# A change to a kernel

A Trainium2 kernel in raw Bass. Each change is traced through the code before it is run; then its result is given, and at the end why.

## The inputs

The reference program's inputs, by name, type and shape:

~~~text
x: float32 [4, 512, 512]
itok_BxS_13_99985: int32 [4, 512]
ctx_2048: float32 [4, 512, 512]
g_xattn: float32 [2]
g_ffn: float32 [2]
L0_ffn_shared_w1: float32 [2, 512, 352]
L0_ffn_shared_b1: float32 [2, 352]
L0_ffn_shared_w2: float32 [2, 352, 512]
L0_ffn_shared_b2: float32 [2, 512]
L0_ffn_routed_w1: float32 [16, 512, 352]
L0_ffn_routed_b1: float32 [16, 352]
L0_ffn_routed_w2: float32 [16, 352, 512]
L0_ffn_routed_b2: float32 [16, 512]
L0_ffn_centroids: float32 [16, 512]
L0_ffn_bias: float32 [16]
L1_xattn_Wq: float32 [512, 512]
L1_xattn_Wk: float32 [512, 512]
L1_xattn_Wv: float32 [512, 512]
L1_ffn_ln_gamma: float32 [512]
L1_ffn_ln_beta: float32 [512]
L1_ffn_spline_bases: float32 [64, 8, 16]
L1_ffn_spline_slopes: float32 [64, 8, 16]
L1_ffn_output_scale: float32 [64]
~~~

## The kernel

This version passes the check below. Parts that the changes do not touch are left out, as marked.

~~~python
import numpy as np
import concourse.bass as bass
from concourse import mybir
from contextlib import ExitStack
f32 = mybir.dt.float32
f16 = mybir.dt.float16
i32 = mybir.dt.int32
u32 = mybir.dt.uint32
ALU = mybir.AluOpType
ACT = mybir.ActivationFunctionType
AX = mybir.AxisListType
P = 128
BATCH, SEQ, D = 4, 512, 512
TOK = BATCH * SEQ
NT = TOK // P
KD = D // P
E1, RANGE1, TOP1 = 4, 25000 // 4, 3
FF, FB = 352, 3
FLAST = FF - 2 * P
NS, NR, KR = 2, 16, 4
NH, HD = 32, 16
GRID, NTILE, DSL, NCL = 16, 64, 8, 8
# ... lines 23 to 30 stand in the diff
    def __init__(self, half, parity):
        self.half, self.p = half, parity
        self.n = half * 2 + parity
    def back(self, k):
        q = self.p - k
        return It(self.half + (q // 2), q % 2)
# ... lines 37 to 39 left out
    def back(self, k):
        return Single(self.n - k)
class Sync:
    def __init__(self, nc):
        self.nc, self.sems, self.phase = nc, {}, 0
    def sem(self, name):
        if name not in self.sems:
            self.sems[name] = self.nc.alloc_semaphore(f"{name}_{self.phase}")
        return self.sems[name]
# ... lines 49 to 52 left out
    def done(self, ins, name):
        ins.then_inc(self.sem(name), 1)
    def moved(self, ins, name, it):
        ins.then_inc(self.sem(f"{name}{it.p}"), 16)
    def wait(self, eng, name, it, each=1):
        self.reach(eng, name, it, (it.n + 1) * each)
    def wait_moved(self, eng, name, it, each=1):
        self.reach(eng, f"{name}{it.p}", it, (it.half + 1) * (16 * each))
# ... lines 61 to 65 left out
    def static(self, eng):
        eng.sem_inc(self.sem("spare_" + eng_name(eng)), 1)
# ... lines 68 to 72 left out
    def start(self, it):
        if self.k and self.per is None:
            self.per = self.k
        assert self.per is None or self.k in (0, self.per)
        self.it, self.k = it, 0
# ... lines 78 to 86 left out
def pipeline(eng, n, stages, unroll=2):
# ... lines 88 to 112 left out
def build(nc, a, out):
    with ExitStack() as ctx:
        S = Sync(nc)
        def sb(mem, name, shape, dt=f32):
            return mem.enter_context(nc.sbuf_tensor("sb_" + name, shape, dt))
        def ps(mem, name, shape, dt=f32):
            return mem.enter_context(nc.psum_tensor("ps_" + name, shape, dt))
        def dram(name, shape, dt=f32):
# ... lines 121 to 131 stand in the diff
            "x2": dram("x2", (TOK, D)),
            "sign": dram("sign", (D,)),
        }
        K = {
            "ident": sb(ctx, "ident", [P, P], f16),
            "tri": sb(ctx, "tri", [P, P], f16),
            "ones": sb(ctx, "ones", [P, P], f16),
            "iota": sb(ctx, "iota", [P, 16]),
# ... lines 140 to 147 stand in the diff
            "iotan": sb(ctx, "iotan", [1, N2]),
        }
        with ExitStack() as mem:
            W, W1, W2 = KD * D, KD * FF, FB * D
# ... lines 152 to 162 left out
        for phase in (phase_routed, phase_queries):
            phase(nc, S, sb, ps, a, R, K)
# ... lines 165 to 171 stand in the diff
    cum = [sb(mem, tag + f"cum{i}", [P, e]) for i in range(2)]
# ... lines 173 to 196 left out
    if row is not None:
# ... lines 198 to 203 stand in the diff
    line(v.tensor_tensor(posi, pos, sp[:, :], ALU.subtract))
def phase_setup(nc, S, sb, ps, a, R, K, part):
    with ExitStack() as mem:
# ... lines 207 to 210 left out
        tot = sb(mem, "tot", [P, E1, NT])
        inc = [sb(mem, f"inc{i}", [P, E1, NT]) for i in range(2)]
# ... lines 213 to 219 stand in the diff
        pp = ps(mem, "pp", [P, 2, E1 * NT])
        W = KD * D
# ... lines 222 to 225 left out
        blk = mem.enter_context(nc.Block())
        @blk.sync
        def _(e):
# ... lines 229 to 231 left out
                e.dma_start(t[:, :], a["c_" + name]).then_inc(S.sem("su_consts"), 16)
# ... lines 233 to 244 stand in the diff
            line.start(It(0, 0))
            line(v.memset(zero[:, :], 0), "su_zero")
# ... lines 247 to 273 left out
                v.tensor_copy(toks[i][:, :], K["tok"][:, i:i + 1])
# ... lines 275 to 278 left out
        def _(e):
            e.wait_ge(S.sem("su_consts"), 16 * 6)
            e.wait_ge(S.sem("su_onehot"), 1)
            o = oh[:, :, :].rearrange("p e t -> p (e t)")
            e.matmul(pp[:, 0, :], K["tri"][:, :], o, start=True, stop=True)
            e.matmul(pp[:, 1, :], K["ones"][:, :], o, start=True, stop=True).then_inc(S.sem("su_count"), 1)
        @blk.scalar
        def _(e):
            e.wait_ge(S.sem("su_gates"), 16)
            e.activation(K["gate"][:, 0:4], g4[:, :], ACT.Tanh).then_inc(S.sem("su_tanh"), 1)
            e.wait_ge(S.sem("su_tanh"), 1)
            e.activation(K["gate"][:, 4:5], K["gate"][:, 0:1], ACT.Copy, scale=UNSCALE)
            e.activation(K["gate"][:, 5:6], K["gate"][:, 1:2], ACT.Copy, scale=1.0 / SA)
            e.activation(K["gate"][:, 6:7], K["gate"][:, 1:2], ACT.Copy, scale=UNSCALE)
            load_split(S, None, e, None, jobs, stage, "su")
# ... lines 294 to 300 stand in the diff
            e.wait_ge(S.sem("su_scatter"), 16 * NT)
def split_jobs(S, jobs, stage, tag):
    def load(e, n):
        src, hi, lo, cols = jobs[n]
        it = It(n // 2, n % 2)
# ... lines 306 to 308 left out
        src, hi, lo, cols = jobs[n]
        it = It(n // 2, n % 2)
# ... lines 311 to 313 left out
        src, hi, lo, cols = jobs[n]
        it = It(n // 2, n % 2)
# ... lines 316 to 333 left out
    line(v.tensor_scalar(T["xs"][it.p][:, :], x, T["mv"][:, 0:1], T["rs"][:, :], ALU.subtract, ALU.mult), tag + "xs")
def pool_rstd(e, S, T, K, tag, it):
    S.wait(e, tag + "var", it)
    S.done(e.tensor_tensor(T["rstd"][:, :], T["ve"][:, :], K["mhalf"][:, :], ALU.pow), tag + "rstd")
def transposes(e, dst, src, ident, n):
    for j in range(n):
        last = e.transpose(dst[:, j, :], src[:, j * P:(j + 1) * P], ident)
# ... lines 341 to 353 left out
def key_stages(nc, S, sb, ps, mem, R, K, part):
    W = KD * D
# ... lines 356 to 365 left out
        def store(it):
            S.wait(e, "kyvt", it)
            S.static(e)
            S.moved(e.dma_start(R["vst"][bass.ds(it.n, 1)].rearrange("a p c -> (a p) c"), vt[it.p][:, :]), "kyvout", it)
            S.wait(e, "kylo", it)
            S.static(e)
            S.moved(e.dma_start(R["kst"][bass.ds(it.n * P, P), :], kp[it.p][:, :]), "kykout", it)
# ... lines 373 to 395 left out
    def init(line, v):
        line(v.memset(vt[0][:, :], 1.0))
        line(v.memset(vt[1][:, :], 1.0), "ky_init")
# ... lines 399 to 430 left out
def phase_layer1(nc, S, sb, ps, a, R, K, part, shared):
    with ExitStack() as mem:
        ch, cl = part["ctx"]
        idx = [sb(mem, f"l1idx{i}", [P, 1], i32) for i in range(2)]
        x = [sb(mem, f"l1x{i}", [P, D]) for i in range(2)]
        T = {"st": sb(mem, "l1st", [P, 6]), "mv": sb(mem, "l1mv", [P, 2]), "ve": sb(mem, "l1ve", [P, 1]),
             "rstd": sb(mem, "l1rstd", [P, 1]), "rs": sb(mem, "l1rs", [P, 1]),
             "xs": [sb(mem, f"l1xs{i}", [P, D]) for i in range(2)]}
        xhl = [sb(mem, f"l1xhl{i}", [P, 2 * D], f16) for i in range(2)]
        xT = [sb(mem, f"l1xT{i}", [P, 2 * KD, P], f16) for i in range(2)]
# ... lines 441 to 446 left out
        pT = ps(mem, "l1pT", [P, 2 * KD, P], f16)
        pP = [ps(mem, f"l1pP{i}", [P, KD * P]) for i in range(2)]
        pY = ps(mem, "l1pY", [P, D])
        W = KD * D
        W1, W2 = KD * FF, FB * D
# ... lines 452 to 455 left out
        load, high_part, low_part = split_jobs(S, jobs, stage, "sh")
        keys = key_stages(nc, S, sb, ps, mem, R, K, part)
        blk = mem.enter_context(nc.Block())
        @blk.sync
        def _(e):
            def indices(it):
                S.wait_moved(e, "l1gather", it.back(2))
                S.static(e)
                S.moved(e.dma_start(idx[it.p][:, :], R["list1"][bass.ds(it.n * P, P), :]), "l1idx", it)
            def store(it):
                S.wait(e, "l1y", it)
                S.static(e)
                S.moved(e.dma_start(R["y1s"][bass.ds(it.n * P, P), :], y[it.p][:, :]), "l1store", it)
            pipeline(e, N1, [(indices, 0), (store, 6)] + keys["sync"](e) + spread_out(e, load, jobs, 1))
# ... lines 470 to 476 stand in the diff
                S.wait_moved(e, "l1idx", it)
                S.wait(e, "l1xs", it.back(2))
                S.static(e)
                S.moved(e.indirect_dma_start(
                    out=x[it.p][:, :], out_offset=None, in_=a["x"],
                    in_offset=bass.IndirectOffsetOnAxis(ap=idx[it.p][:, :], axis=0)), "l1gather", it)
            pipeline(e, N1, [(lambda it: pool_rstd(e, S, T, K, "l1", it), 1), (gather, 0)] + keys["gpsimd"](e))
        @blk.scalar
        def _(e):
            e.wait_ge(S.sem("ky_init"), 1)
            def yout(it):
                S.wait(e, "l1mm2", it)
                S.wait_moved(e, "l1store", it.back(2))
# ... lines 490 to 521 left out
                low(v.tensor_tensor(xhl[it.p][:, D:], T["xs"][it.p][:, :], xhl[it.p][:, 0:D], ALU.subtract), "l1xl")
# ... lines 523 to 527 left out
            def hidden(it):
                back.start(it)
                S.wait(v, "l1sq", it)
                S.wait(v, "l1hh", it.back(2))
                back(v.tensor_tensor(h[it.p][:, :], sg[it.p][:, :], sq[it.p][:, :], ALU.mult), "l1h")
                S.wait(v, "l1hh", it)
                back(v.tensor_tensor(hl[it.p][:, :], h[it.p][:, :], hh[it.p][:, :], ALU.subtract), "l1hl")
# ... lines 535 to 563 left out
def split_terms(first, second, blocks):
    return [(x, w, k) for k in range(blocks) for x, w in ((first[0], second[0]), (first[0], second[1]), (first[1], second[0]))]
def phase_shared(nc, S, sb, ps, a, R, K, shared):
    W1, W2 = KD * FF, FB * D
    with ExitStack() as mem:
        w1, w2, cen = shared["w1"], shared["w2"], shared["cen"]
        b1r = sb(mem, "shb1r", [P, NS * FB])
        b1 = sb(mem, "shb1", [P, NS * FB])
# ... lines 572 to 583 stand in the diff
        xhl = [sb(mem, f"shxhl{i}", [P, 2 * D], f16) for i in range(2)]
        xT = [sb(mem, f"shxT{i}", [P, 2 * KD, P], f16) for i in range(2)]
# ... lines 586 to 588 left out
        xo = [sb(mem, f"shxo{i}", [P, D]) for i in range(2)]
        sig = [sb(mem, f"shsig{i}", [P, NR]) for i in range(2)]
        sc = sb(mem, "shsc", [P, NR])
        top = sb(mem, "shtop", [P, 8])
# ... lines 593 to 595 left out
        m = [sb(mem, f"shm{i}", [P, NR], f16) for i in range(2)]
# ... lines 597 to 603 stand in the diff
        pH = [ps(mem, f"shpH{i}", [P, FB * P]) for i in range(NS)]
        pY = [ps(mem, f"shpY{i}", [P, D]) for i in range(2)]
        pR = ps(mem, "shpR", [P, NR])
        pC = ps(mem, "shpC", [P, 2, NR])
        blk = mem.enter_context(nc.Block())
        @blk.sync
        def _(e):
            e.dma_start(b1r[:, :], a["sb1"]).then_inc(S.sem("sh_small"), 16)
            e.dma_start(bias[:, :], bass.AP(a["bias"].tensor, 0, [[0, P], [1, NR]])).then_inc(S.sem("sh_small"), 16)
            def load(it):
# ... lines 614 to 616 left out
            def store_norm(it):
# ... lines 618 to 629 stand in the diff
        def _(e):
            def gather(it):
# ... lines 632 to 637 left out
                S.moved(e.indirect_dma_start(
                    out=y1[it.p][:, :], out_offset=None, in_=R["y1s"],
                    in_offset=bass.IndirectOffsetOnAxis(ap=pidx[it.p][:, :], axis=0)), "shgather", it)
# ... lines 641 to 654 stand in the diff
                S.wait(e, "shr1", it.back(2))
# ... lines 656 to 659 left out
            for p in range(2):
                S.wait_moved(e, "shscatter", It(NT // 2 - 1, p), KR)
# ... lines 662 to 692 left out
        def _(v):
# ... lines 694 to 701 left out
            stats, front, low, rt, back, last_, fin = (Line(S, v, f"shdve{i}") for i in range(7))
            def spread(it):
                stats.start(it)
                S.wait(v, "shx1", it)
                row_stats(stats, v, S, T, x1[it.p][:, :], "sh")
# ... lines 707 to 713 stand in the diff
                S.wait(v, "shxh", it)
                low(v.tensor_tensor(xhl[it.p][:, D:], T["xs"][it.p][:, :], xhl[it.p][:, 0:D], ALU.subtract), "shxl")
            def choose(it):
# ... lines 717 to 726 left out
                with nc.allow_low_precision(reason="sums of at most one one"):
                    rt(v.tensor_reduce(m[it.p][:, :], oh[it.p][:, :, :].rearrange("p k e -> p e k"), AX.X, ALU.add), "shm")
# ... lines 729 to 736 stand in the diff
                last_(v.tensor_tensor(pos[:, :], pC[:, 0, :], base[:, :], ALU.add))
# ... lines 738 to 745 stand in the diff
                S.wait(v, "shhh", it)
                S.wait(v, "shdown", it.back(2))
                back(v.tensor_tensor(hl[it.p][:, :, :], h[it.p][:, :, :], hh[it.p][:, :, :], ALU.subtract), "shhl")
            def finish(it):
# ... lines 750 to 757 stand in the diff
            tail = Line(S, v, "shtail")
            tail.start(It(0, 0))
# ... lines 760 to 766 stand in the diff
                S.wait(e, "shxT", it)
                S.wait(e, "shsig", it.back(1))
                xs = (xT[it.p][:, 0:KD, :], xT[it.p][:, KD:, :])
                terms = split_terms(xs, cen, KD)
# ... lines 771 to 787 left out
            def down(it):
                S.wait(e, "shhl", it)
                S.wait(e, "shxo", it.back(2))
# ... lines 791 to 802 left out
def phase_routed(nc, S, sb, ps, a, R, K):
    W1, W2 = KD * FF, FB * D
    EW = 2 * (W1 + W2)
    NP = 4
# ... lines 807 to 834 stand in the diff
                at = expert(n)[1]
                S.wait(e, "rohi", it.back(2), 2)
                S.moved(e.dma_start(raw[:, bass.ds(at, W1)], a["rw1"][bass.ds(n, 1)].rearrange("e p c -> (e p) c")), "roraw", it)
                S.moved(e.dma_start(raw[:, bass.ds(at + W1, W2)], a["rw2"][bass.ds(n, 1)].rearrange("e p c -> (e p) c")), "roraw", it)
            def small(it):
                for j, (src, cols, at, _, _) in enumerate(pieces):
                    n = (it.n - direct) * 2 * NP + j
# ... lines 842 to 881 stand in the diff
                S.wait(e, "rolo", it.back(2), 2)
# ... lines 883 to 886 left out
            def small(it):
                for j, (src, cols, at, o, _) in enumerate(pieces):
# ... lines 889 to 891 left out
                        e.wait_ge(S.sem("rolo"), 2 * (it.n - 1))
# ... lines 893 to 934 stand in the diff
                    v.wait_ge(S.sem("rohi"), it.n * 2 + i + 1)
                    S.done(v.scalar_tensor_tensor(wt[:, bass.ds(to + o + cols, cols)], raw[:, bass.ds(at + x, cols)], SW,
                                                  wt[:, bass.ds(to + o, cols)], ALU.mult, ALU.subtract), "rolo")
            def small(it):
                for j, (src, cols, at, o, half) in enumerate(pieces):
                    v.wait_ge(S.sem("roph"), (it.n - direct) * 2 * NP + j + 1)
                    o = it.n * EW + o
# ... lines 942 to 1001 stand in the diff
             "xs": [sb(mem, f"quxs{i}", [P, D]) for i in range(2)]}
        xhl = [sb(mem, f"quxhl{i}", [P, 2 * D], f16) for i in range(2)]
        xT = [sb(mem, f"quxT{i}", [P, 2 * KD, P], f16) for i in range(2)]
# ... lines 1005 to 1009 left out
        pT = [ps(mem, f"qupT{i}", [P, 2 * KD, P], f16) for i in range(2)]
        pQ = [ps(mem, f"qupQ{i}", [P, D]) for i in range(2)]
        jobs = [(a["wqT"], wq[0][:, :], wq[1][:, :], W)]
        blk = mem.enter_context(nc.Block())
        @blk.sync
        def _(e):
            load_split(S, e, None, None, jobs, stage, "qw")
# ... lines 1017 to 1023 stand in the diff
                S.moved(e.dma_start(R["x2"][bass.ds(it.n * P, P), :], x2[it.p][:, :]), "quxout", it)
            def store(it):
                S.wait(e, "qulo", it)
                S.static(e)
                S.moved(e.dma_start(R["qst"][bass.ds(it.n * P, P), :], qp[it.p][:, :]), "ququt", it)
            pipeline(e, NT, [(load, 0), (store_x, 1), (store, 6)])
            for p in range(2):
                S.wait_moved(e, "quxout", It(NT // 2 - 1, p))
# ... lines 1032 to 1053 stand in the diff
            def high(it):
# ... lines 1055 to 1074 left out
        def _(v):
            load_split(S, None, None, v, jobs, stage, "qw")
# ... lines 1077 to 1089 stand in the diff
                row_stats(stats, v, S, T, x2[it.p][:, :], "qu")
# ... lines 1091 to 1125 left out
def phase_attention(nc, S, sb, ps, a, R, K, out):
    G = NH // 4
    NG = BATCH * G
    with ExitStack() as keep:
        o = sb(keep, "o", [P, NT * D])
        ident = sb(keep, "ident32", [P, P])
        oh = sb(keep, "laoh", [P, NT * NTILE])
        xs = sb(keep, "laxs", [P, NT * DSL])
        lo, hi = sb(keep, "lalo", [P, NT]), sb(keep, "lahi", [P, NT])
        kept = (oh, xs, lo, hi)
        with ExitStack() as mem:
# ... lines 1137 to 1148 left out
            def _(e):
                e.dma_start(ident[:, :], a["c_ident32"]).then_inc(S.sem("at_ident"), 16)
# ... lines 1151 to 1204 left out
            def _(e):
                pipeline(e, NG, choice["gpsimd"](e))
# ... lines 1207 to 1245 left out
    oh, xs, lo, hi = kept
# ... lines 1247 to 1252 left out
    xin = sb(mem, "laxin", [P, D])
# ... lines 1254 to 1326 left out
            one(v.scalar_tensor_tensor(x3[:, :], o[:, bass.ds(t.n * D, D)], K["gate"][:, 2:3], xin[:, :],
                                       ALU.mult, ALU.add), "lax3")
# ... lines 1329 to 1334 left out
            two(v.scalar_tensor_tensor(o[:, bass.ds(t.n * D, D)], z[:, :], K["gate"][:, 3:4], x3[:, :], ALU.mult, ALU.add))
# ... lines 1336 to 1364 left out
def phase_last(nc, S, sb, ps, a, R, K, o, ident, kept, out):
    BIG = 1e30
    oh, xs, lo, hi = kept
    with ExitStack() as mem:
# ... lines 1369 to 1388 left out
        pH = [ps(mem, f"lapH{i}", [P, 1024], f16)[:, 0:P] for i in range(2)]
        pT = [[ps(mem, f"lapT{i}{j}", [P, 512]) for j in range(2)] for i in range(2)]
        blk = mem.enter_context(nc.Block())
        TG = DSL * GRID
# ... lines 1393 to 1404 left out
        def _(e):
            e.wait_ge(S.sem("ladelta"), 1)
            finish(e, 1)
        @blk.sync
        def _(e):
# ... lines 1410 to 1413 left out
            def store(it):
                e.wait_ge(S.sem(f"lares{it.p}"), it.half + 1)
                S.static(e)
                S.moved(e.dma_start(out[bass.ds(it.n * P, P), :], o[:, bass.ds(it.n * D, D)]), "laout", it)
            pipeline(e, NT, [(store, 0)])
            for p in range(2):
                S.wait_moved(e, "laout", It(NT // 2 - 1, p))
        @blk.scalar
        def _(e):
            def turn(it):
                S.wait(e, "laH", it)
                S.wait(e, "laT", it.back(2))
                S.done(e.activation(ohT[it.p][:, :], pH[it.p], ACT.Copy), "laohT")
            pipeline(e, NT // 2, [(turn, 0)])
# ... lines 1428 to 1478 left out
            tail(v.tensor_scalar(osc[:, :], osc[:, :], K["gate"][:, 3:4], None, ALU.mult))
# ... lines 1480 to 1483 left out
        def _(e):
            for i in range(2):
                e.wait_ge(S.sem(f"laext{i}"), 1)
                e.transpose(pE[:, i, :], ext[i][:, :], ident[:, :]).then_inc(S.sem("laE"), 1)
            for i in range(2):
                e.wait_ge(S.sem("lacol1"), 1)
                e.transpose(pB[:, i, :], colb[i][:, :], ident[0:NTILE, 0:NTILE]).then_inc(S.sem("laB"), 1)
# ... lines 1491 to 1496 left out
            def look(it):
                S.wait(e, "laohT", it)
                S.wait(e, "lapick", it.back(2))
                for j in range(2):
                    r = slice(NTILE * j, NTILE * j + NTILE)
                    last = e.matmul(pT[it.p][j][:, 0:2 * TG + 1], ohT[it.p][r, :], tab[r, :], start=True, stop=True)
                S.done(last, "laT")
            pipeline(e, NT // 2, [(turn, 0), (look, 1)])
def layout(x, itok, ctx, gx, gf, sw1, sb1, sw2, sb2, rw1, rb1, rw2, rb2, cen, bias, wq, wk, wv,
           gamma, beta, bases, slopes, oscale):
    def rows(w):
        w = w.reshape(w.shape[:-2] + (w.shape[-2] // P, P, w.shape[-1]))
        return np.ascontiguousarray(np.swapaxes(w, -3, -2)).reshape(w.shape[:-3] + (P, -1))
    def second(w, b):
        z = np.zeros(w.shape[:-2] + (FB * P - FF - 1, w.shape[-1]), w.dtype)
        return rows(np.concatenate([w, b[..., None, :], z], axis=-2))
    def column(b):
        z = np.zeros(b.shape[:-1] + (FB * P - FF,), b.dtype)
        b = np.concatenate([b, z], axis=-1)
        return np.ascontiguousarray(b.reshape(-1, P).T)
# ... lines 1517 to 1519 left out
    return {
        "x": x.reshape(TOK, D),
        "ids": np.ascontiguousarray(itok.reshape(NT, P).T),
# ... lines 1523 to 1529 stand in the diff
        "gamma": gamma.reshape(1, D), "beta": beta.reshape(1, D),
# ... lines 1531 to 1534 left out
        "c_tri": (rowi[:, None] < rowi[None, :]).astype(np.float16),
# ... lines 1536 to 1541 stand in the diff
    import concourse.bacc as bacc
# ... lines 1543 to 1557 left out
~~~

## The check

Each version is built for the chip and then run in the instruction-level simulator with its race detector on. The run must end, and the outputs must be finite and agree with the reference within bounds. A version can fail by a data race, a semaphore race, a deadlock, NaN or inf, wrong values, a read of memory that it has not written, or a refusal by the build. The simulator fills memory that was never written with NaN and refuses most reads of bytes that still belong to an earlier tile.

## Change 1, to the kernel above

~~~diff
--- before.py
+++ after.py
@@ -23,8 +23,10 @@
 EPS = 1e-5
 EPS_RMS = 1e-6
 CAP = TOK
-N1 = NT + E1
-N2 = NT * KR + NR
+N1 = NT + E1 - 1
+N2 = NT * KR + NR - 1
+LIST2 = NR * CAP + (N2 + 1) * P
+ROWS = TOK + P
 SA, SW = 16.0, 64.0
 UNSCALE = 1.0 / (SA * SW)
 class It:
@@ -121,11 +123,11 @@
             return nc.dram_tensor(name, shape, dt).ap()
         R = {
             "list1": dram("list1", (N1 * P, 1), i32),
-            "list2": dram("list2", (NR * CAP + N2 * P, 1), i32),
+            "list2": dram("list2", (LIST2, 2), i32),
             "y1s": dram("y1s", (N1 * P, D)),
-            "xn2": dram("xn2", (TOK, 2 * D), f16),
-            "x2a": dram("x2a", (TOK, D)),
-            "ys": dram("ys", (N2 * P, D)),
+            "xn2": dram("xn2", (ROWS, 2 * D), f16),
+            "x2a": dram("x2a", (ROWS, D)),
+            "x2b": dram("x2b", (ROWS, D)),
             "kst": dram("kst", (TOK, 4 * D), f16),
             "vst": dram("vst", (NT, P, NH * (HD + 1))),
             "qst": dram("qst", (TOK, 4 * D), f16),
@@ -140,8 +142,6 @@
             "tok": sb(ctx, "tok", [P, NT], i32),
             "gate": sb(ctx, "gate", [P, 8]),
             "pos1": sb(ctx, "pos1", [P, NT], i32),
-            "pos2": sb(ctx, "pos2", [P, NT * KR], i32),
-            "g2f": sb(ctx, "g2f", [P, NT * KR]),
             "tab1": sb(ctx, "tab1", [1, N1], i32),
             "tab2": sb(ctx, "tab2", [1, 2, N2], i32),
             "mhalf": sb(ctx, "mhalf", [P, 1]),
@@ -165,7 +165,7 @@
             S.clear()
         phase_attention(nc, S, sb, ps, a, R, K, out)
 def make_table(line, v, mem, sb, tag, e, n, count, K, expert, row, pos, posi):
-    cols = pos.shape[1]
+    cols = pos.shape[1] if posi is not None else 1
     gt = sb(mem, tag + "gt", [P, e, 16])
     lim = sb(mem, tag + "lim", [P, 16])
     nt = sb(mem, tag + "nt", [P, e])
@@ -198,6 +198,8 @@
         line(v.tensor_tensor(ge[:, :, :], ge[:, :, :], bcast(skip[0:1, 0:1], [(0, n), (1, e)]), ALU.mult))
         line(v.tensor_reduce(st[:, :], ge[:, :, :], AX.X, ALU.add))
         line(v.scalar_tensor_tensor(row, K["iotan"][0:1, 0:n], float(P), st[:, :], ALU.mult, ALU.add))
+    if posi is None:
+        return
     line(v.tensor_tensor(gp[:, :, :], bcast(pos, [(1, cols), (0, e)]), bcast(end[:, 0:1], [(0, cols), (1, e)]), ALU.is_ge))
     line(v.tensor_tensor(gp[:, :, :], gp[:, :, :], bcast(skip[:, 0:1], [(0, cols), (1, e)]), ALU.mult))
     line(v.tensor_reduce(sp[:, :], gp[:, :, :], AX.X, ALU.add))
@@ -213,7 +215,7 @@
         pos = sb(mem, "pos", [P, E1, NT])
         sel = sb(mem, "sel", [P, E1, NT])
         posf = sb(mem, "posf", [P, NT])
-        zero = sb(mem, "zero", [P, (NR * CAP + N2 * P) // P], i32)
+        zero = sb(mem, "zero", [P, D], i32)
         posb = [sb(mem, f"posb{i}", [P, 1], i32) for i in range(NT)]
         toks = [sb(mem, f"toks{i}", [P, 1], i32) for i in range(NT)]
         g4 = sb(mem, "g4", [P, 4])
@@ -233,12 +235,15 @@
             e.dma_start(ids[:, :], a["ids"]).then_inc(S.sem("su_ids"), 16)
             e.dma_start(g4[:, :], bass.AP(a["gates"].tensor, 0, [[0, P], [1, 4]])).then_inc(S.sem("su_gates"), 16)
             e.wait_ge(S.sem("su_zero"), 1)
-            for name in ("list1", "list2"):
-                rows = R[name].shape[0]
-                e.dma_start(R[name].rearrange("(p c) o -> p (c o)", p=P), zero[:, 0:rows // P])\
-                    .then_inc(S.sem("su_list0"), 16)
+            e.dma_start(R["list1"].rearrange("(p c) o -> p (c o)", p=P), zero[:, 0:N1]).then_inc(S.sem("su_list0"), 16)
+            e.dma_start(R["list2"].rearrange("(p c) o -> p (c o)", p=P), a["c_list2"]).then_inc(S.sem("su_list2"), 16)
+            for name in ("x2a", "x2b"):
+                e.dma_start(R[name][TOK:, :], zero[:, :].bitcast(f32)).then_inc(S.sem("su_dummy"), 16)
+            e.dma_start(R["xn2"][TOK:, :], zero[:, :].bitcast(f16)).then_inc(S.sem("su_dummy"), 16)
             load_split(S, e, None, None, jobs, stage, "su")
-            e.wait_ge(S.sem("su_list0"), 32)
+            e.wait_ge(S.sem("su_list0"), 16)
+            e.wait_ge(S.sem("su_list2"), 16)
+            e.wait_ge(S.sem("su_dummy"), 48)
         @blk.vector
         def _(v):
             line = Line(S, v, "su_dve")
@@ -294,7 +299,7 @@
         @blk.gpsimd
         def _(e):
             e.wait_ge(S.sem("su_pos"), 1)
-            e.wait_ge(S.sem("su_list0"), 32)
+            e.wait_ge(S.sem("su_list0"), 16)
             for i in range(NT):
                 e.indirect_dma_start(out=R["list1"], out_offset=bass.IndirectOffsetOnAxis(ap=posb[i][:, :], axis=0),
                                      in_=toks[i][:, :], in_offset=None).then_inc(S.sem("su_scatter"), 16)
@@ -470,7 +475,7 @@
             for p in range(2):
                 S.wait_moved(e, "kyvout", It(NT // 2 - 1, p))
                 S.wait_moved(e, "kykout", It(NT // 2 - 1, p))
-                S.wait_moved(e, "l1store", It(N1 // 2 - 1, p))
+                S.wait_moved(e, "l1store", It((N1 - 1 - p) // 2, p))
         @blk.gpsimd
         def _(e):
             def gather(it):
@@ -572,12 +577,12 @@
         bias = sb(mem, "shbias", [P, NR])
         base = sb(mem, "shbase", [P, NR])
         pidx = [sb(mem, f"shpidx{i}", [P, 1], i32) for i in range(2)]
-        tokb = [sb(mem, f"shtok{i}", [P, 1], i32) for i in range(2)]
+        entry = [sb(mem, f"shentry{i}", [P, KR, 2], i32) for i in range(2)]
         posb = [sb(mem, f"shposb{i}", [P, KR], i32) for i in range(2)]
         xin = [sb(mem, f"shxin{i}", [P, D]) for i in range(2)]
         y1 = [sb(mem, f"shy1{i}", [P, D]) for i in range(2)]
         x1 = [sb(mem, f"shx1{i}", [P, D]) for i in range(2)]
-        r1 = sb(mem, "shr1", [P, NT * D])
+        r1 = [sb(mem, f"shr1{i}", [P, D]) for i in range(2)]
         T = {"st": sb(mem, "shst", [P, 6]), "mv": sb(mem, "shmv", [P, 2]), "ve": sb(mem, "shve", [P, 1]),
              "rstd": sb(mem, "shrstd", [P, 1]), "rs": sb(mem, "shrs", [P, 1]),
              "xs": [sb(mem, f"shxs{i}", [P, D]) for i in range(2)]}
@@ -597,7 +602,6 @@
         pos = sb(mem, "shpos", [P, NR])
         pk = sb(mem, "shpk", [P, KR, NR])
         pf = sb(mem, "shpf", [P, KR])
-        pos2f = sb(mem, "shpos2f", [P, NT * KR])
         gs = sb(mem, "shgs", [P, 1])
         gr = sb(mem, "shgr", [P, 1])
         pT = [ps(mem, f"shpT{i}", [P, 2 * KD, P], f16) for i in range(2)]
@@ -618,12 +622,17 @@
                 S.wait(e, "shxl", it)
                 S.static(e)
                 S.moved(e.dma_start(R["xn2"][bass.ds(it.n * P, P), :], xhl[it.p][:, :]), "shxnout", it)
+            def store_residual(it):
+                S.wait(e, "shr1", it)
+                S.static(e)
+                S.moved(e.dma_start(R["x2b"][bass.ds(it.n * P, P), :], r1[it.p][:, :]), "shr1out", it)
             def store(it):
                 S.wait(e, "shxo", it)
                 S.static(e)
                 S.moved(e.dma_start(R["x2a"][bass.ds(it.n * P, P), :], xo[it.p][:, :]), "shstore", it)
-            pipeline(e, NT, [(load, 0), (store_norm, 2), (store, 6)])
+            pipeline(e, NT, [(load, 0), (store_norm, 2), (store_residual, 2), (store, 6)])
             for p in range(2):
+                S.wait_moved(e, "shr1out", It(NT // 2 - 1, p))
                 S.wait_moved(e, "shstore", It(NT // 2 - 1, p))
                 S.wait_moved(e, "shxnout", It(NT // 2 - 1, p))
         @blk.gpsimd
@@ -641,14 +650,14 @@
             def scatter(it):
                 S.wait_moved(e, "shscatter", it.back(2), KR)
                 S.static(e)
-                S.done(e.tensor_copy(tokb[it.p][:, :], K["tok"][:, bass.ds(it.n, 1)]), "shtokb")
+                S.done(e.tensor_copy(entry[it.p][:, :, 0], K["tok"][:, bass.ds(it.n, 1)].to_broadcast((P, KR))), "shtokb")
                 S.wait(e, "shtokb", it)
                 S.wait(e, "shposb", it)
                 S.static(e)
                 for k in range(KR):
                     S.moved(e.indirect_dma_start(
                         out=R["list2"], out_offset=bass.IndirectOffsetOnAxis(ap=posb[it.p][:, k:k + 1], axis=0),
-                        in_=tokb[it.p][:, :], in_offset=None), "shscatter", it)
+                        in_=entry[it.p][:, k, :], in_offset=None), "shscatter", it)
             def first_residual(it):
                 S.wait_moved(e, "shgather", it)
                 S.wait_moved(e, "shxin", it)
@@ -707,7 +716,8 @@
             def norm(it):
                 front.start(it)
                 normed(front, v, S, T, x1[it.p][:, :], "sh", it)
-                front(v.scalar_tensor_tensor(r1[:, bass.ds(it.n * D, D)], T["xs"][it.p][:, :], K["gate"][:, 5:6],
+                S.wait_moved(v, "shr1out", it.back(2))
+                front(v.scalar_tensor_tensor(r1[it.p][:, :], T["xs"][it.p][:, :], K["gate"][:, 5:6],
                                              x1[it.p][:, :], ALU.mult, ALU.add), "shr1")
             def parts(it):
                 low.start(it)
@@ -729,8 +739,9 @@
                 rt(v.tensor_reduce(gs[:, :], top[:, 0:KR], AX.X, ALU.add))
                 rt(v.tensor_scalar(gs[:, :], gs[:, :], 1e-8, None, ALU.max))
                 rt(v.reciprocal(gr[:, :], gs[:, :]))
-                rt(v.tensor_scalar(K["g2f"][:, bass.ds(it.n * KR, KR)], top[:, 0:KR],
-                                   gr[:, :], K["gate"][:, 1:2], ALU.mult, ALU.mult))
+                S.wait_moved(v, "shscatter", it.back(2), KR)
+                rt(v.tensor_scalar(entry[it.p][:, :, 1].bitcast(f32), top[:, 0:KR],
+                                   gr[:, :], K["gate"][:, 6:7], ALU.mult, ALU.mult))
             def place(it):
                 last_.start(it)
                 S.wait(v, "shcount", it)
@@ -738,8 +749,6 @@
                 last_(v.tensor_tensor(base[:, :], pC[:, 1, :], base[:, :], ALU.add), "shbase")
                 last_(v.tensor_tensor(pk[:, :, :], oh[it.p][:, :, :], bcast(pos[:, 0:1], [(0, KR), (1, NR)]), ALU.mult))
                 last_(v.tensor_reduce(pf[:, :], pk[:, :, :], AX.X, ALU.add))
-                last_(v.tensor_copy(pos2f[:, bass.ds(it.n * KR, KR)], pf[:, :]))
-                S.wait_moved(v, "shscatter", it.back(2), KR)
                 last_(v.tensor_copy(posb[it.p][:, :], pf[:, :]), "shposb")
             def hidden(it):
                 back.start(it)
@@ -750,8 +759,7 @@
                 fin.start(it)
                 S.wait(v, "shdown", it)
                 S.wait_moved(v, "shstore", it.back(2))
-                fin(v.scalar_tensor_tensor(xo[it.p][:, :], pY[it.p][:, :], K["gate"][:, 6:7], r1[:, bass.ds(it.n * D, D)],
-                                           ALU.mult, ALU.add), "shxo")
+                fin(v.tensor_scalar(xo[it.p][:, :], pY[it.p][:, :], K["gate"][:, 6:7], None, ALU.mult), "shxo")
             pipeline(v, NT, [(spread, 2), (finish, 6), (norm, 2), (place, 5), (parts, 2),
                              (choose, 4), (hidden, 4)])
             v.wait_ge(S.sem("shbase"), NT)
@@ -760,7 +768,7 @@
             cnt = sb(mem, "shcnt", [P, NR])
             tail(v.scalar_tensor_tensor(cnt[:, :], K["iota"][:, :], -float(CAP), base[:, :], ALU.mult, ALU.add))
             make_table(tail, v, mem, sb, "t2", NR, N2, cnt[:, :], K, K["tab2"][0:1, 0, :], K["tab2"][0:1, 1, :],
-                       pos2f[:, :], K["pos2"][:, :])
+                       None, None)
         @blk.tensor
         def _(e):
             def up(it):
@@ -807,28 +815,26 @@
     with ExitStack() as mem:
         wt = sb(mem, "rowt", [P, NR * EW], f16)
         raw = wt[:, :].bitcast(f32)
-        b1 = sb(mem, "rob1", [P, FF])
+        b1 = sb(mem, "rob1", [P, NR * FB])
         piece = [sb(mem, f"ropiece{i}", [P, W2 // NP]) for i in range(2)]
-        last_row = R["list2"].shape[0] - P
         direct = NR - 2
         pieces = [("rw1", W1 // NP, c, c, W1) for c in range(0, W1, W1 // NP)]
         pieces += [("rw2", W2 // NP, c, 2 * W1 + c, W2) for c in range(0, W2, W2 // NP)]
-        idx = [sb(mem, f"roidx{i}", [P, 1], i32) for i in range(2)]
+        entry = sb(mem, "roentry", [P, N2, 2], i32)
         xg = [sb(mem, f"roxg{i}", [P, 2 * D], f16) for i in range(2)]
         xT = [sb(mem, f"roxT{i}", [P, 2 * KD, P], f16) for i in range(2)]
-        h = sb(mem, "roh", [P, FF + 1])
-        hhl = [sb(mem, f"rohhl{i}", [P, 2, FF + 2], f16) for i in range(2)]
-        hT = sb(mem, "rohT", [P, 2 * FB, P], f16)
-        y = sb(mem, "roy", [P, D])
+        h = sb(mem, "roh", [P, FB * P])
+        hhl = [sb(mem, f"rohhl{i}", [P, 2, FB * P], f16) for i in range(2)]
+        y = [sb(mem, f"roy{i}", [P, D]) for i in range(2)]
         pT = [ps(mem, f"ropT{i}", [P, 2 * KD, P], f16) for i in range(2)]
-        pH = [ps(mem, f"ropH{i}", [P, FF]) for i in range(2)]
-        pUw = ps(mem, "ropU", [P, FB * P])
-        pU = pUw[:, :].bitcast(f16).rearrange("p (b n) -> p b n", n=P)
+        pH = [ps(mem, f"ropH{i}", [P, FB * P]) for i in range(2)]
         pY = [ps(mem, f"ropY{i}", [P, D]) for i in range(2)]
         halves = ((0, 0, W1), (2 * W1, W1, W2))
         blk = mem.enter_context(nc.Block())
         def expert(n):
             return n * EW, (n + 2) * (EW // 2)
+        def look(e, it):
+            return e.value_load(K["tab2"][0:1, 0, bass.ds(it.n, 1)], min_val=0, max_val=NR - 1)
         @blk.sync
         def _(e):
             def weights(n, it):
@@ -842,40 +848,39 @@
                     if n >= 2:
                         e.wait_ge(S.sem("ropl"), n - 1)
                     e.dma_start(piece[j % 2][:, 0:cols], a[src][it.n][:, at:at + cols]).then_inc(S.sem(f"ropiece{j % 2}"), 16)
-            def indices(it):
-                row = e.value_load(K["tab2"][0:1, 1, bass.ds(it.n, 1)], min_val=0, max_val=last_row)
-                S.wait_moved(e, "rogather", it.back(2))
-                S.static(e)
-                S.moved(e.dma_start(idx[it.p][:, :], R["list2"][bass.ds(row, P), :]), "roidx", it)
-            def store(it):
-                S.wait(e, "roy", it)
-                S.static(e)
-                S.moved(e.dma_start(R["ys"][bass.ds(it.n * P, P), :], y[:, :]), "rostore", it)
-            def bias(it):
-                ex = e.value_load(K["tab2"][0:1, 0, bass.ds(it.n, 1)], min_val=0, max_val=NR - 1)
-                S.wait(e, "robias", it.back(1))
-                S.static(e)
-                e.dma_start(b1[:, :], a["rb1"][bass.ds(ex, 1), :].to_broadcast((P, FF))).then_inc(S.sem("rob1"), 16)
-            ahead = 1
+            def entries(it):
+                row = e.value_load(K["tab2"][0:1, 1, bass.ds(it.n, 1)], min_val=0, max_val=LIST2 - P)
+                S.moved(e.dma_start(entry[:, bass.ds(it.n, 1), :].rearrange("p n c -> p (n c)"), R["list2"][bass.ds(row, P), :]),
+                        "roentry", it)
+            e.dma_start(b1[:, :], a["rb1"]).then_inc(S.sem("rob1"), 16)
             weights(0, It(0, 0))
-            for n in range(1, ahead):
-                weights(n, It(n // 2, n % 2))
-            pipeline(e, N2, [(bias, 3), (indices, 0), (store, 6),
-                             (lambda it: weights(it.n, it), -ahead, ahead, direct), (small, 0, direct, NR)])
+            pipeline(e, N2, [(entries, 0), (lambda it: weights(it.n, it), -1, 1, direct), (small, 0, direct, NR)])
+        @blk.gpsimd
+        def _(e):
+            for n in range(N2 + 4):
+                if n < N2:
+                    it = It(n // 2, n % 2)
+                    S.wait_moved(e, "roentry", it)
+                    S.wait(e, "roT", it.back(2))
+                    S.moved(e.indirect_dma_start(
+                        out=xg[it.p][:, :], out_offset=None, in_=R["xn2"],
+                        in_offset=bass.IndirectOffsetOnAxis(ap=entry[:, n, 0:1], axis=0)), "rogather", it)
+                if n >= 4:
+                    it = It((n - 4) // 2, n % 2)
+                    S.wait(e, "roy", it)
+                    S.wait_moved(e, "roadd", it.back(2))
+                    S.moved(e.indirect_dma_start(
+                        out=R["x2b" if it.p else "x2a"],
+                        out_offset=bass.IndirectOffsetOnAxis(ap=entry[:, n - 4, 0:1], axis=0),
+                        in_=y[it.p][:, :], in_offset=None, compute_op=ALU.add), "roadd", it)
             for p in range(2):
-                S.wait_moved(e, "rostore", It(N2 // 2 - 1, p))
-        @blk.gpsimd
-        def _(e):
-            def gather(it):
-                S.wait_moved(e, "roidx", it)
-                S.wait(e, "roT", it.back(2))
-                S.static(e)
-                S.moved(e.indirect_dma_start(
-                    out=xg[it.p][:, :], out_offset=None, in_=R["xn2"],
-                    in_offset=bass.IndirectOffsetOnAxis(ap=idx[it.p][:, :], axis=0)), "rogather", it)
-            pipeline(e, N2, [(gather, 0)])
+                S.wait_moved(e, "roadd", It((N2 - 1 - p) // 2, p))
         @blk.scalar
         def _(e):
+            ex = {}
+            e.wait_ge(S.sem("rob1"), 16)
+            S.done(e.activation(b1[:, :], b1[:, :], ACT.Copy, scale=SA), "rob1s")
+            e.wait_ge(S.sem("rob1s"), 1)
             e.wait_ge(S.sem("ro_init"), 1)
             def high(it):
                 S.wait_moved(e, "roraw", it, 2)
@@ -893,42 +898,38 @@
                     S.done(e.activation(wt[:, it.n * EW + o:it.n * EW + o + cols], piece[j % 2][:, 0:cols], ACT.Copy, scale=SW), "roph")
             def yout(it):
                 S.wait(e, "rodown", it)
-                S.wait_moved(e, "rostore", it.back(1))
-                S.done(e.activation(y[:, :], pY[it.p][:, :], ACT.Copy, scale=UNSCALE), "roy")
+                S.wait_moved(e, "roadd", it.back(2))
+                gate = entry[:, bass.ds(it.n, 1), 1].bitcast(f32)
+                S.done(e.activation(y[it.p][:, :], pY[it.p][:, :], ACT.Copy, scale=gate), "roy")
+            def choose(it):
+                ex["bias"] = look(e, it)
             def hidden(it):
-                S.wait(e, "robias", it)
-                S.done(e.activation(h[:, 0:FF], h[:, 0:FF], ACT.Relu, scale=SA), "roh")
+                S.wait(e, "roup", it)
+                S.wait(e, "rohl", it.back(1))
+                S.static(e)
+                for f in range(FB):
+                    n = FLAST if f == FB - 1 else P
+                    last = e.activation(h[0:n, f * P:(f + 1) * P], pH[it.p][0:n, f * P:(f + 1) * P], ACT.Relu,
+                                        bias=b1[0:n, bass.ds(ex["bias"] * FB + f, 1)], scale=UNSCALE * SA)
+                S.done(last, "roh")
                 S.wait(e, "roh", it)
-                S.wait(e, "roU", it.back(2))
-                S.done(e.activation(hhl[it.p][:, 0, 0:FF + 1], h[:, :], ACT.Copy), "rohh")
-            pipeline(e, N2, [(yout, 6), (hidden, 3), (high, 0, 0, direct), (small, 0, direct, NR)])
+                S.wait(e, "rodown", it.back(2))
+                S.done(e.activation(hhl[it.p][:, 0, :], h[:, :], ACT.Copy), "rohh")
+            pipeline(e, N2, [(choose, 3), (hidden, 3), (yout, 4), (high, 0, 0, direct), (small, 0, direct, NR)])
         @blk.vector
         def _(v):
             init = Line(S, v, "roinit")
             init.start(It(0, 0))
-            init(v.memset(h[:, FF:], SA))
-            init(v.memset(pUw[:, :], 0.0), "ro_init")
-            mid, pre, back, last = (Line(S, v, f"rodve{i}") for i in range(4))
+            init(v.memset(h[:, :], 0.0))
+            init(v.memset(h[FLAST:FLAST + 1, 2 * P:], SA), "ro_init")
             def evacuate(it):
-                mid.start(it)
                 S.wait(v, "roT", it)
                 S.wait(v, "roup", it.back(2))
-                mid(v.tensor_copy(xT[it.p][:, :, :], pT[it.p][:, :, :]), "roxT")
-            def hidden(it):
-                pre.start(it)
-                S.wait(v, "roup", it)
-                S.wait(v, "rohl", it.back(1))
-                v.wait_ge(S.sem("rob1"), (it.n + 1) * 16)
-                pre(v.scalar_tensor_tensor(h[:, 0:FF], pH[it.p][:, :], UNSCALE, b1[:, :], ALU.mult, ALU.add), "robias")
+                S.done(v.tensor_copy(xT[it.p][:, :, :], pT[it.p][:, :, :]), "roxT")
             def parts(it):
-                back.start(it)
                 S.wait(v, "rohh", it)
-                back(v.tensor_tensor(hhl[it.p][:, 1, 0:FF + 1], h[:, :], hhl[it.p][:, 0, 0:FF + 1], ALU.subtract), "rohl")
-            def turned(it):
-                last.start(it)
-                S.wait(v, "roU", it)
-                S.wait(v, "rodown", it.back(1))
-                last(v.tensor_copy(hT[:, :, :], pU[:, :, :]), "rohT")
+                S.wait(v, "rodown", it.back(2))
+                S.done(v.tensor_tensor(hhl[it.p][:, 1, :], h[:, :], hhl[it.p][:, 0, :], ALU.subtract), "rohl")
             def low(it):
                 to, at = expert(it.n)
                 for i, (o, x, cols) in enumerate(halves):
@@ -942,60 +943,52 @@
                     last = v.scalar_tensor_tensor(wt[:, o + half:o + half + cols], piece[j % 2][:, 0:cols], SW,
                                                   wt[:, o:o + cols], ALU.mult, ALU.subtract)
                     S.done(last, "ropl")
-            pipeline(v, N2, [(evacuate, 2), (hidden, 3), (turned, 4), (parts, 3), (low, 0, 0, direct), (small, 0, direct, NR)])
+            pipeline(v, N2, [(evacuate, 2), (parts, 3), (low, 0, 0, direct), (small, 0, direct, NR)])
         @blk.tensor
         def _(e):
             ex = {}
-            def look(it):
-                for name, tile in (("up", it), ("down", it.back(2))):
+            def choose(it):
+                for name, tile in (("up", it), ("down", it.back(1))):
                     if not isinstance(tile.n, int) or 0 <= tile.n < N2:
-                        ex[name] = e.value_load(K["tab2"][0:1, 0, bass.ds(tile.n, 1)], min_val=0, max_val=NR - 1)
+                        ex[name] = look(e, tile)
             def ready(it):
                 S.wait(e, "rolo", it, 2)
             def small_ready(it):
                 e.wait_ge(S.sem("ropl"), 2 * NP * (it.n - direct + 1))
             def up(it):
                 S.wait(e, "roxT", it)
-                S.wait(e, "robias", it.back(2))
+                S.wait(e, "roh", it.back(2))
                 xs = (xT[it.p][:, 0:KD, :], xT[it.p][:, KD:, :])
-                terms = split_terms(xs, (0, W1), KD)
-                for j, (x, w, k) in enumerate(terms):
-                    last = e.matmul(pH[it.p][:, :], x[:, k, :], wt[:, bass.ds(ex["up"] * EW + (w + k * FF), FF)],
-                                    start=j == 0, stop=j == len(terms) - 1)
+                for f in range(FB):
+                    n = FLAST if f == FB - 1 else P
+                    terms = split_terms((0, W1), xs, KD)
+                    for j, (w, x, k) in enumerate(terms):
+                        last = e.matmul(pH[it.p][0:n, f * P:(f + 1) * P],
+                                        wt[:, bass.ds(ex["up"] * EW + (w + k * FF + f * P), n)], x[:, k, :],
+                                        start=j == 0, stop=j == len(terms) - 1)
                 S.done(last, "roup")
-            def turn_hidden(it):
-                S.wait(e, "rohl", it)
-                S.wait(e, "rohT", it.back(1))
-                for i in range(2):
-                    for f in range(FB):
-                        n = FLAST + 1 if f == FB - 1 else P
-                        last = e.transpose(pU[0:n, i * FB + f, :], hhl[it.p][:, i, f * P:f * P + n], K["ident"][:, :])
-                S.done(last, "roU")
             def turn(it):
                 S.wait_moved(e, "rogather", it)
                 S.wait(e, "roxT", it.back(2))
                 S.done(transposes(e, pT[it.p], xg[it.p], K["ident"][:, :], 2 * KD), "roT")
             def down(it):
-                S.wait(e, "rohT", it)
+                S.wait(e, "rohl", it)
                 S.wait(e, "roy", it.back(2))
-                terms = split_terms((0, FB), (0, W2), FB)
+                terms = split_terms((0, 1), (0, W2), FB)
                 for j, (x, w, k) in enumerate(terms):
                     n = FLAST + 1 if k == FB - 1 else P
-                    last = e.matmul(pY[it.p][:, :], hT[0:n, x + k, :],
+                    last = e.matmul(pY[it.p][:, :], hhl[it.p][0:n, x, k * P:(k + 1) * P],
                                     wt[0:n, bass.ds(ex["down"] * EW + (2 * W1 + w + k * D), D)],
                                     start=j == 0, stop=j == len(terms) - 1)
                 S.done(last, "rodown")
-            pipeline(e, N2, [(look, 3, 0, N2 + 2), (turn, 2), (ready, 3, 0, direct), (small_ready, 3, direct, NR), (up, 3),
-                             (turn_hidden, 4), (down, 5)],
-                     unroll=4)
+            pipeline(e, N2, [(turn, 2), (choose, 3, 0, N2 + 1), (ready, 3, 0, direct), (small_ready, 3, direct, NR),
+                             (up, 3), (down, 4)], unroll=4)
 def phase_queries(nc, S, sb, ps, a, R, K):
     W = KD * D
     with ExitStack() as mem:
         wq = [sb(mem, f"quw{i}", [P, W], f16) for i in range(2)]
         stage = [sb(mem, f"qustage{i}", [P, W]) for i in range(2)]
-        pidx = [sb(mem, f"qupidx{i}", [P, KR], i32) for i in range(2)]
-        xin = [sb(mem, f"quxin{i}", [P, D]) for i in range(2)]
-        yg = [sb(mem, f"quyg{i}", [P, KR, D]) for i in range(2)]
+        xin = [sb(mem, f"quxin{i}", [P, 2, D]) for i in range(2)]
         x2 = [sb(mem, f"qux2{i}", [P, D]) for i in range(2)]
         T = {"st": sb(mem, "qust", [P, 6]), "mv": sb(mem, "qumv", [P, 2]), "ve": sb(mem, "quve", [P, 1]),
              "rstd": sb(mem, "qurstd", [P, 1]), "rs": sb(mem, "qurs", [P, 1]),
@@ -1017,7 +1010,8 @@
             def load(it):
                 S.wait(e, "qux2", it.back(2))
                 S.static(e)
-                S.moved(e.dma_start(xin[it.p][:, :], R["x2a"][bass.ds(it.n * P, P), :]), "quxin", it)
+                for i, name in enumerate(("x2a", "x2b")):
+                    S.moved(e.dma_start(xin[it.p][:, i, :], R[name][bass.ds(it.n * P, P), :]), "quxin", it)
             def store_x(it):
                 S.wait(e, "qux2", it)
                 S.static(e)
@@ -1032,22 +1026,11 @@
                 S.wait_moved(e, "ququt", It(NT // 2 - 1, p))
         @blk.gpsimd
         def _(e):
-            def gather(it):
-                S.wait_moved(e, "qugather", it.back(2), KR)
-                S.wait(e, "qux2", it.back(2))
-                S.static(e)
-                S.done(e.tensor_copy(pidx[it.p][:, :], K["pos2"][:, bass.ds(it.n * KR, KR)]), "qupidx")
-                S.wait(e, "qupidx", it)
-                S.static(e)
-                for k in range(KR):
-                    S.moved(e.indirect_dma_start(
-                        out=yg[it.p][:, k, :], out_offset=None, in_=R["ys"],
-                        in_offset=bass.IndirectOffsetOnAxis(ap=pidx[it.p][:, k:k + 1], axis=0)), "qugather", it)
             def low(it):
                 S.wait(e, "quxh", it)
                 S.static(e)
                 S.done(e.tensor_tensor(xhl[it.p][:, D:], T["xs"][it.p][:, :], xhl[it.p][:, 0:D], ALU.subtract), "quxl")
-            pipeline(e, NT, [(lambda it: pool_rstd(e, S, T, K, "qu", it), 2), (gather, 0), (low, 2)])
+            pipeline(e, NT, [(lambda it: pool_rstd(e, S, T, K, "qu", it), 2), (low, 2)])
         @blk.scalar
         def _(e):
             load_split(S, None, e, None, jobs, stage, "qw")
@@ -1077,13 +1060,9 @@
             sum_, stats, front, heads0, heads1, heads2 = (Line(S, v, f"qudve{i}") for i in range(6))
             def combine(it):
                 sum_.start(it)
-                S.wait_moved(v, "qugather", it, KR)
-                S.wait_moved(v, "quxin", it)
+                S.wait_moved(v, "quxin", it, 2)
                 S.wait_moved(v, "quxout", it.back(2))
-                for k in range(KR):
-                    sum_(v.scalar_tensor_tensor(x2[it.p][:, :], yg[it.p][:, k, :], K["g2f"][:, bass.ds(it.n * KR + k, 1)],
-                                                (xin if k == 0 else x2)[it.p][:, :], ALU.mult, ALU.add),
-                         "qux2" if k == KR - 1 else None)
+                sum_(v.tensor_tensor(x2[it.p][:, :], xin[it.p][:, 0, :], xin[it.p][:, 1, :], ALU.add), "qux2")
             def spread(it):
                 stats.start(it)
                 S.wait(v, "qux2", it)
@@ -1523,7 +1502,7 @@
         "gates": np.concatenate([gx[0:1], gf[0:1], gx[1:2], gf[1:2]]),
         "ctxT": rows(np.ascontiguousarray(ctx.transpose(0, 2, 1))),
         "sw1": rows(sw1), "sb1": column(sb1), "sw2": second(sw2, sb2),
-        "rw1": rows(rw1), "rb1": rb1, "rw2": second(rw2, rb2),
+        "rw1": rows(rw1), "rb1": column(rb1), "rw2": second(rw2, rb2),
         "cenT": rows(np.ascontiguousarray(cen.T)), "bias": bias.reshape(1, NR),
         "wqT": rows(np.ascontiguousarray(wq.T)), "wkT": rows(np.ascontiguousarray(wkh.T)),
         "wvT": rows(np.ascontiguousarray(wvh.T)),
@@ -1536,6 +1515,7 @@
         "c_ones": np.ones((P, P), np.float16),
         "c_iota": np.tile(np.arange(16, dtype=np.float32), (P, 1)),
         "c_tok": (np.arange(NT)[None, :] * P + rowi[:, None]).astype(np.int32),
+        "c_list2": np.stack([TOK + np.arange(LIST2) % P, np.zeros(LIST2)], axis=1).astype(np.int32).reshape(P, -1),
         "c_iotan": np.arange(N2, dtype=np.float32)[None, :],
     }
 def kernel(**inputs):
~~~

### Trace

1. Hunks in order.
 - Constants: N1 = 19, N2 = 79, LIST2 = 43008, ROWS = 2176.
 - DRAM: `list2` gains a column; `x2b` is added; `xn2`, `x2a`, `x2b` gain 128 rows; `ys` goes.
 - K: `pos2` and `g2f` go.
 - `make_table`: early return when `posi is None`.
 - Setup: `zero` is [P, D]; `su_list0`, `su_list2`, `su_dummy`.
 - Layer 1: final `l1store` wait.
 - Shared: `entry` [P, 4, 2] by parity, `r1` by parity, `shr1out`, `xo` without residual.
 - Routed: `entry` [P, 79, 2], semaphores `roentry` and `roadd`, transposed up product, `hT`/`pU` removed, `y` by parity, accumulate scatter.
 - Queries: two loads per tile into `xin`, `quxin` counted twice.
 - Host: `rb1` as columns, `c_list2`.

2. Counts. Can 79 tiles hold the routed work? There are 2048·4 = 8192 entries over 16 experts; the ceilings sum to at most floor((8192 + 16·127)/128) = 79. For layer 1, floor((2048 + 4·127)/128) = 19. Final `l1store` waits: p=0 gives half 9, ten stores (0..18 even); p=1 gives half 8, nine stores. These match. How `pipeline` treats an odd trip count is left out.

3. Setup. `list2` viewed by partition is 43008/128·2 = 672 values, and `c_list2` reshaped to P rows is also 672. The `zero` bitcasts give 512 f32 and 1024 f16 values per partition, matching the three dummy-row destinations. `su_dummy` receives 3·16 = 48 and is waited at 48. Dummy entries are TOK + index mod 128, so any 128-row window holds distinct dummy rows, and these rows exist in all three tensors. Closed.

4. Shared, residual. `norm` waits `shr1out` for `it.back(2)` before writing `r1[it.p]`; `store_residual` waits `shr1`. Tile 2 therefore waits for store 0 at `shr1out0` = 16, and store 2 cannot be issued before that. Only one increment is in flight per parity. Closed by that wait.

5. Shared, `entry`. Pool writes column 0 after waiting `shscatter` back(2) times KR; VectorE writes column 1 after the same wait. Could the scatter read column 1 too early? It waits `shposb`, which `place` raises. For one tile `choose` has delay 4 and `place` delay 5, so the gate write precedes on VectorE. The Trainium skill gives VectorE's queue as strict FIFO, though it warns that this alone does not make a same-engine read see the write. Here the reader is a DMA behind several later, semaphore-chained instructions. The risk is small.

6. Scale. The gate is top/sum times `gate[:, 6]`, which is the gate times UNSCALE, so `yout` multiplying `pY` by it equals the old UNSCALE followed by `g2f`. `x2a` holds the shared product, `x2b` the residual, and queries adds both. The arithmetic agrees.

7. Routed up and down. Each `pH` is 384 f32 = 1536 bytes, in one bank; two each of `pT`, `pH` and `pY` take six banks. The last block has 96 output partitions; `h` rows 96.. are memset to 0 and row 96 to SA, and `down` reads 97 rows there. `hidden` waits `rohl` back(1) before rewriting `h`; both `hhl` writers wait `rodown` back(2); `up` waits `roh` back(2) for `pH`; `down` waits `roy` back(2) for `pY`. These close.

8. Routed space against the old kernel: `b1` −1216, two `idx` −8, `entry` +632, `h` +124, `hhl` +240, `hT` −1536, `y` +2048, totalling +284 bytes; `pos2` and `g2f` return 512. The sum shrinks.

9. Accumulation. Tile n adds to `x2a` for even n and `x2b` for odd n. Gpsimd waits `roadd` back(2) before the next add: n = 2 waits `roadd0` ≥ 16, and n = 78 waits `roadd0` ≥ 39·16. Same-tensor adds are thus serial, and rows within one tile are distinct tokens or dummies. Final waits: p=0 gives 40·16, p=1 gives 39·16. Closed by the back(2) wait.

10. `roentry`. The producer is `entries`: a value_load, then `S.moved(e.dma_start(entry...), "roentry", it)`. `moved` adds 16 to `roentry0` or `roentry1`. The consumer is gpsimd, `S.wait_moved(e, "roentry", it)`, at (half + 1)·16: tile 0 at 16, tile 2 at 32, tile 78 at 640. Is DMA n finished before DMA n + 2 is issued? The removed `indices` had `S.wait_moved(e, "rogather", it.back(2))`, whose gather had itself waited for the index DMA. `entries` has no wait.

11. Does another wait on the sync queue supply it? `weights` waits `rohi` back(2), raised by ScalarE after `roraw`, never after `roentry`. So even where `weights` delays the queue, landing of the raw weights says nothing of an entry DMA. `weights` and `small` end with the 16 experts, n = 0..15. From there to n = 78 nothing on sync stops: entries 16, 18, 20 and so on are in flight together on `roentry0`.

12. Consequence. Tile 16 waits `roentry0` ≥ 9·16 = 144. With entry 14 complete the semaphore is at 128; entry 16 may give 10 of its increments while entry 18 gives 6, and the sum is 144. The wait passes with part of `entry[:, 16, :]` absent, and the gather reads it. The Trainium skill's DMA page describes this case: two DMAs in flight sharing a semaphore let the wait pass early, since engines finish independently, and it asks for one semaphore per in-flight slot. Separate columns of `entry` protect the bytes from overwriting, not the count. Same-queue issue does not help, as that page says completion is not FIFO per issuing engine. The finding stands.

13. Other counted DMAs. `quxin`: two per tile, waited at twice the count, and the next pair waits `qux2` back(2). `rogather`: reissue waits `roT` back(2), which follows the earlier gather. `rob1`: one DMA, waited at 16. None repeats step 12.

14. Weighing. The one open fault is `roentry`: intermediate waits that a later DMA's increments can help meet, from the removal of the back(2) throttle. The unordered read of `entry` is the same fault seen from memory. The pair of increments is unordered in every build, so a detector of semaphore races should report it first; if it instead assumes a queue's DMAs complete in order, the kernel could pass. The forecast is a semaphore race.

Verdict before the run: it fails with a semaphore race (chance of passing: 20 in 100).

### Result

The version failed with a semaphore race.

~~~text
SemaphoreRace: SP (I-6377) increments semaphore 102:roentry0_3 from 16 to 32 and is not ordered after Pool (I-6642)'s wait for it >= 16, which can be met by SP (I-6323) (incremented it to 16) and also by this update: on hardware the wait may pass after either.
~~~

## Trying a fix

Steps 10 to 12 found it: SP's I-6323 and I-6377 are the `entries` loads of tiles 0 and 2 on `roentry0`, and Pool's I-6642 is tile 0's wait for 16. Waiting for `rogather` two tiles back orders each load after that wait.

~~~diff
--- before.py
+++ after.py
@@ -851,4 +851,6 @@
             def entries(it):
                 row = e.value_load(K["tab2"][0:1, 1, bass.ds(it.n, 1)], min_val=0, max_val=LIST2 - P)
+                S.wait_moved(e, "rogather", it.back(2))
+                S.static(e)
                 S.moved(e.dma_start(entry[:, bass.ds(it.n, 1), :].rearrange("p n c -> p (n c)"), R["list2"][bass.ds(row, P), :]),
                         "roentry", it)
~~~

Gather n - 2 is issued after Pool's wait on `roentry`, so its completion orders entry load n. Gather n needs that load, so `rogather` gains no race. No cycle shows: gather n - 2 needs `roT` of n - 4 and the add of n - 7, whose weights were issued earlier. The odd trip count and faults hidden behind this one are the remaining risk; no space changes. Chance of passing: 73 in 100.

The patched version passed the check.

The pass bears out the forecast: the two added lines close the race, and no race on `rogather` or cycle appeared with 79 tiles (the patched version was not run on a chip). It cures the fault. The argument that no cycle arises rests also on the left-out lines of `pipeline` and `reach`, so the printed code alone does not prove it. Entry loads can no longer run far ahead of the gathers, an overlap given up; the per-tile columns of `entry` stay. Waiting for `roT` two tiles back, which follows the same gather, would also order the loads.

## Why change 1 failed

The rule that decides the case: an increment that a wait did not count must be ordered after that wait or after the increments it counted. Before the change, `S.wait_moved(e, "rogather", it.back(2))` in `indices` supplied that order. The `S.static(e)` beside it only adds 1 to a spare semaphore.

A chip could be harmed: the Trainium skill's DMA page says that two DMAs in flight on one semaphore let a wait pass before the first has fully landed, and reports stale partitions. Here the gather could take indices from `entry` bytes not yet written (not run).

The trace in hindsight. The verdict before the run was right. Steps 10 and 12 decided it. Step 11 is false in "never after `roentry`". ScalarE's list puts `hidden` (delay 3) ahead of `high` (delay 0), and `hidden` waits `roup`, which follows the gather and so the entry DMA. That indirect chain likely reaches back about five tiles at `entries`, assuming the left-out `pipeline` keeps the listed order, so it does not cover the tile two back. Step 12's example, tile 16 at 144, is arithmetically right, but the message shows the race already at the first wait. The failing result settles step 14's doubt: the detector does not take one queue's DMAs as completing in order. The patched version's pass agrees with step 14 that this was the one open fault.

To carry over. When a DMA's destination gets a column per tile and its buffer-reuse wait is dropped, check whether that wait also ordered each later increment of the shared semaphore after the earlier wait on it, or after the increments which that wait counts. Separate bytes do not make a shared count safe.
